# A change to a kernel

A Trainium2 kernel in raw Bass. Each change is traced through the code before it is run; then its result is given, and at the end why.

## The inputs

From the reference program:

~~~python
kernel_name = 'mk_lm_tower_d2_tok_ids1024_r4_85170c'
~~~

The reference program's inputs, by name, type and shape:

~~~text
x: int32 [8, 1024]
L0_tok_embed_table: float32 [64, 256]
L0_tok_conv_w: float32 [256, 256, 4]
L0_tok_conv_b: float32 [256]
L0_tok_norm_w: float32 [256]
L0_attn_conv_w: float32 [512, 256, 3]
L0_attn_conv_b: float32 [512]
L0_attn_in_w: float32 [512, 512]
L0_attn_in_b: float32 [512]
L0_attn_A_log: float32 [512, 16]
L0_attn_Dskip: float32 [512]
L0_attn_dt_w: float32 [512, 512]
L0_attn_dt_b: float32 [512]
L0_attn_Bp_w: float32 [16, 512]
L0_attn_Bp_b: float32 [16]
L0_attn_Cp_w: float32 [16, 512]
L0_attn_Cp_b: float32 [16]
L0_attn_out_w: float32 [256, 512]
L0_attn_out_b: float32 [256]
L0_ffn_gate_W: float32 [256, 4]
L0_ffn_gate_b: float32 [4]
L0_ffn_W1: float32 [4, 256, 256]
L0_ffn_b1: float32 [4, 256]
L0_ffn_g1: float32 [4, 256]
L0_ffn_be1: float32 [4, 256]
L0_ffn_W2: float32 [4, 256, 256]
L0_ffn_b2: float32 [4, 256]
L0_ffn_g2: float32 [4, 256]
L0_ffn_be2: float32 [4, 256]
L1_attn_W_qkv: float32 [256, 768]
L1_attn_W_o: float32 [256, 256]
L1_ffn_tile_sigs: float32 [8, 32]
L1_ffn_W: float32 [8, 256, 256]
L1_ffn_b: float32 [8, 256]
~~~

## The kernel

This version passes the check below. Parts that the changes do not touch are left out, as marked.

~~~python
from contextlib import ExitStack
import numpy as np
import concourse.bass as bass
from concourse import mybir
ALU = mybir.AluOpType
ACT = mybir.ActivationFunctionType
F32 = mybir.dt.float32
BF16 = mybir.dt.bfloat16
I32 = mybir.dt.int32
AX_X = mybir.AxisListType.X
P = 128
B = 8
S = 1024
D = 256
NT = S // P
DC = D // P
HALF = 512
NH = S // HALF
VOCAB = 64
TAPS = 4
E = 512
EC = E // P
NS = 16
K3 = 3
NE = 4
HEADS = 16
DH = 16
QUADS = HEADS // 4
TILES = 8
PDIM = 32
RMS_EPS = 1.1920929e-07
LN_EPS = 1e-05
MASKED = -1e30
class Signal:
    def __init__(self, sem, per_batch, start):
        self.sem, self.per_batch, self.start = sem, per_batch, start
    def at(self, b, n):
        return b * self.per_batch + (n + self.start)
class Chain:
    def __init__(self, eng, signal, base):
        self.eng, self.sem, self.base, self.n = eng, signal.sem, base, 0
    def step(self, ins):
        self.n += 1
        ins.then_inc(self.sem, 1)
    def settle(self):
        self.eng.wait_ge(self.sem, self.base + self.n)
MAX_GROUPS = [(i, c * HALF, min((i + 1) * P - c * HALF, HALF), (i * P) // HALF == c)
              for i in range(NT) for c in range(NH) if c * HALF < (i + 1) * P]
PROB_GROUPS = [(i, max(half * HALF, i * P), (half + 1) * HALF - max(half * HALF, i * P), i * P >= half * HALF)
               for half in range(NH) for i in range(NT) if i * P < (half + 1) * HALF]
def by_heads(groups, banks):
    units = []
    for group in groups:
        size = banks * (2 if group[2] <= HALF // 2 else 1)
        units += [(*group, tuple(range(j, j + size))) for j in range(0, 4, size)]
    return units
MAX_UNITS = by_heads(MAX_GROUPS, 1)
PROB_UNITS = by_heads(PROB_GROUPS, 2)
RAW = len(MAX_UNITS)
UNITS = len(PROB_UNITS)
HALF_UNITS = sum(t0 < HALF for i, t0, cols, diag, heads in PROB_UNITS)
SLOTS = 2
LAG = SLOTS
PROBS = 3
EARLY = 8
STACKS = 3
Q_PARTS = (0, 0, 1, 1, 0, 2)
K_PARTS = (0, 1, 0, 1, 2, 0)
STACK = DH * len(Q_PARTS)
SHIFT = 3
BIAS_ROWS = 96
PASS = 2 * NS
STEPS = NE * NT // 2
# ... lines 74 to 90 left out
FIRST = [("raw", 0, k) for k in range(RAW)] + [("rows", 0, 0)] + [("raw", 1, k) for k in range(EARLY)]
PLANS = [turn_plan(g) for g in range(QUADS)]
LAST = [("y", QUADS - 1, 1)]
SIDE = {unit: k for k, unit in enumerate(FIRST + [u for plan in PLANS for side in plan for u in side] + LAST)}
assert len(SIDE) == QUADS * (RAW + 1 + NH)
def side_bank(at):
    return 4 + at % 4 if at < RAW else at % 2
def build(nc, a, out):
    with ExitStack() as ctx:
        def sb(name, shape, dt=F32):
            return ctx.enter_context(nc.sbuf_tensor(name, shape, dt))
        def signal(name, per_batch=0, start=0):
            return Signal(ctx.enter_context(nc.semaphore(name)), per_batch, start)
        ident = sb("ident", [P, P])
# ... lines 105 to 141 left out
        xn = sb("xn", [P, NT, D])
        xT = sb("xT", [P, DC, S + 2])
        stats = sb("stats", [P, NT, 6])
        mv = sb("mv", [P, NT, 2])
        deviation = sb("deviation", [P, NT])
        rstd = sb("rstd", [P, NT])
# ... lines 148 to 155 left out
        gate = sb("gate", [P, NT, NE])
# ... lines 157 to 195 left out
        delta = buf_delta[:, :].rearrange("p (c s) -> p c s", c=EC)
        du = buf_du[:, :].rearrange("p (c s) -> p c s", c=EC)
        y = buf_y[:, :].rearrange("p (c s) -> p c s", c=EC)
        decay = buf_decay[:, :].rearrange("p (c s) -> p c s", c=EC)
        scan = buf_scan[:, :].rearrange("p (c s) -> p c s", c=4)
        drive = buf_u[:, 0:2 * S].rearrange("p (c s) -> p c s", c=2)
        c_rows = buf_u[:, 2 * S:4 * S].rearrange("p (c s) -> p c s", c=2)
# ... lines 203 to 224 left out
        qk_dram = nc.dram_tensor("qk_parts", (4, SHIFT, P, S), BF16, kind="Internal").ap()
        ps = ctx.enter_context(nc.psum_tensor("ps", [P, 8, HALF], F32))
        def heads_view(bank, cols, heads):
            if len(heads) == 2:
                return ps[:, bank:bank + 2, 0:cols]
            return ps[:, bank:bank + 2, :].rearrange("p r (h s) -> p (r h) s", h=2)[:, :, 0:cols]
        def raw_view(bank, cols, heads):
            return ps[:, bank, 0:len(heads) * (HALF // len(heads))]\
                .rearrange("p (h s) -> p h s", h=len(heads))[:, :, 0:cols]
        def probs_view(slot, cols, heads):
            if len(heads) == 2:
                return probs[:, slot, :, 0:cols]
            return probs[:, slot, :, :].rearrange("p r (h s) -> p (r h) s", h=2)[:, :, 0:cols]
        def tile_bank(i):
            return ps[:, i // 2, (i % 2) * D:(i % 2 + 1) * D]
        def span(i):
            return slice(1 + i * P, 1 + (i + 1) * P)
# ... lines 242 to 251 left out
        onehot_done = signal("onehot_done", 2)
# ... lines 253 to 258 left out
        ln_stats = signal("ln_stats", 4 * NT // 2)
        ln_dev = signal("ln_dev", 4 * NT // 2)
        ln_rstd = signal("ln_rstd", 4 * NT // 2)
        ln_norm = signal("ln_norm", 4 * NT)
# ... lines 263 to 269 left out
        sp_exp = signal("sp_exp", EC)
        sp_ln = signal("sp_ln", EC)
        delta_ready = signal("delta_ready", EC)
        du_ready = signal("du_ready", EC)
        y_init = signal("y_init", EC)
        bc_mm = signal("bc_mm", 1)
        bc_split = signal("bc_split", 1)
        b_rows_mm = signal("b_rows_mm", 2 * NS)
        c_rows_mm = signal("c_rows_mm", 2 * NS)
        c_rows_out = signal("c_rows_out", 2 * NS, start=1)
        decay_ready = signal("decay_ready", NS * EC, start=1)
        drive_ready = signal("drive_ready", NS * EC, start=1)
        scan_ready = signal("scan_ready", NS * EC, start=4)
        read_out = signal("read_out", NS * EC, start=4)
        y_added = signal("y_added", NS * EC, start=4)
        y_out = signal("y_out", EC)
        mix_mm = signal("mix_mm", NT // 2)
        gate_mm = signal("gate_mm", 1)
        gate_shift = signal("gate_shift", 1)
        gate_exp = signal("gate_exp", 1)
# ... lines 290 to 308 left out
        out_added = signal("out_added", STEPS)
# ... lines 310 to 334 left out
        routed = signal("routed", TILES, start=2)
# ... lines 336 to 349 left out
        ALL_IN = 16 * len(loads)
        def alone(eng):
            eng.sem_inc(passed.sem, 1)
# ... lines 353 to 360 left out
            def place_quad(b, g):
                for r, which in enumerate((Q_PARTS, K_PARTS)):
                    for m, t in enumerate(which):
                        src = qk_dram[2 * (g // 2) + r, t].rearrange("(q j d) s -> q d j s", q=2, j=4)[g % 2]
                        sp.dma_start(stack[g % STACKS][r][DH * m:DH * (m + 1), :, :], src).then_inc(placed[g].sem, 16)
            def place_rows(b, g):
                sp.wait_ge(side_read.sem, side_read.at(b, SIDE["rows", g, 0] + 1))
                for j in range(4):
                    sp.dma_start(stack[g % STACKS][0][STACK:STACK + SHIFT, j, :],
                                 max_rows[SHIFT * j:SHIFT * (j + 1), g % 2, :]).then_inc(rows_placed[g].sem, 16)
            def load_ids(b):
                for j in range(TAPS):
                    late = TAPS - 1 - j
                    half = slice((j % 2) * VOCAB, (j % 2 + 1) * VOCAB)
                    sp.dma_start(ids[half, j // 2, late:S],
                                 a["x"][b, 0:S - late].partition_broadcast(VOCAB)).then_inc(ids_in.sem, 16)
# ... lines 377 to 418 left out
        def _(pool):
# ... lines 420 to 430 left out
            pool.wait_ge(prep_dve.sem, PREP_DVE)
            pool.memset(ids[:, :, 0:TAPS - 1], -1).then_inc(ids_clear.sem, 1)
            with pool.Fori(0, B) as b:
                for q in range(2):
                    with pool.Fori(0, NS // 2) as m:
                        for k in range(2):
                            for j in range(2):
                                pool.wait_ge(c_rows_out.sem, c_rows_out.at(b, q * NS + k + 1) + m * 2)
                                pool.wait_ge(scan_ready.sem, scan_ready.at(b, PASS * q + 2 * k + j + 1) + m * 4)
                                nc.gpsimd.tensor_tensor(scan[:, 2 * k + j, :], scan[:, 2 * k + j, :], c_rows[:, k, :],
                                                        ALU.mult).then_inc(read_out.sem, 1)
                pool.wait_ge(mix_mm.sem, mix_mm.at(b, NT // 2))
                alone(pool)
# ... lines 444 to 481 left out
        def _(act):
# ... lines 483 to 489 left out
            def copy_turned(b, k, p):
                act.wait_ge(ln_turned.sem, ln_turned.at(b, k * 4 + p + 1))
                nc.scalar.activation(xT[:, :, 1 + 2 * P * p:1 + 2 * P * (p + 1)],
                                     ps[:, 6 + p % 2, :].rearrange("p (c s) -> p c s", c=DC),
                                     ACT.Copy).then_inc(xT_ready.sem, 1)
            def root(dst, src, scale, eps, done):
                nc.scalar.activation(dst, src, ACT.Sqrt, bias=eps[:, 0:1], scale=scale).then_inc(done.sem, 1)
            def norm_root(b, norm, p):
                tiles = slice(2 * p, 2 * p + 2)
                act.wait_ge(ln_stats.sem, ln_stats.at(b, norm * NT // 2 + p + 1))
                root(deviation[:, tiles], mv[:, tiles, 1], 1.0, ln_eps, ln_dev)
            def norm_and_turn(b, norm, k):
                for kind, p in (("root", 0), ("root", 1), ("root", 2), ("copy", 0), ("root", 3), ("copy", 1),
                                ("copy", 2), ("copy", 3)):
                    if kind == "root":
                        norm_root(b, norm, p)
                    else:
                        copy_turned(b, k, p)
            act.wait_ge(prep_dve.sem, PREP_DVE)
            with act.Fori(0, B) as b:
# ... lines 510 to 543 left out
                                             bias=1.0).then_inc(sp_ln.sem, 1)
                act.wait_ge(bc_split.sem, bc_split.at(b, 1))
                act.wait_ge(delta_ready.sem, delta_ready.at(b, EC))
                act.wait_ge(du_ready.sem, du_ready.at(b, EC))
                act.wait_ge(y_init.sem, y_init.at(b, EC))
                alone(act)
                def state_pair(q, m):
                    for k in range(2):
                        states = m * 2 + k
                        act.wait_ge(c_rows_mm.sem, c_rows_mm.at(b, q * NS + k + 1) + m * 2)
                        act.wait_ge(read_out.sem, read_out.at(b, PASS * q + 2 * k - 2) + m * 4)
                        nc.scalar.activation(c_rows[:, k, :], ps[:, 2:4, :].rearrange("p r s -> p (r s)"),
                                             ACT.Copy).then_inc(c_rows_out.sem, 1)
                        for j in range(2):
                            act.wait_ge(scan_ready.sem, scan_ready.at(b, PASS * q + 2 * k + j - 3) + m * 4)
                            alone(act)
                            c = 2 * q + j
                            nc.scalar.activation(decay[:, 2 * k + j, :], delta[:, c, :], ACT.Exp,
                                                 scale=neg_a[:, states, c:c + 1]).then_inc(decay_ready.sem, 1)
                def y_to_sbuf(q):
                    for j in range(2):
                        act.wait_ge(y_added.sem, y_added.at(b, PASS * (q + 1) - 1 + j))
                        nc.scalar.activation(y[:, 2 * q + j, :], ps[:, 4 + 2 * j:6 + 2 * j, :].rearrange("p r s -> p (r s)"),
                                             ACT.Copy).then_inc(y_out.sem, 1)
                for q in range(2):
                    state_pair(q, 0)
                    if q == 1:
                        y_to_sbuf(0)
                    with act.Fori(1, NS // 2) as m:
                        state_pair(q, m)
                y_to_sbuf(1)
                norm_and_turn(b, 1, 1)
                for k in range(STEPS + 2):
                    if k < STEPS:
                        act.wait_ge(hid_stats.sem, hid_stats.at(b, k + 1))
                        root(exp_dev[:, 0, k % 2, :], exp_mv[:, 0, k % 2, :, 1], 1.0, ln_eps, hid_dev)
                    if k == 0:
                        act.wait_ge(gate_shift.sem, gate_shift.at(b, 1))
                        nc.scalar.activation(gate[:, :, :], gate[:, :, :], ACT.Exp).then_inc(gate_exp.sem, 1)
                    if k >= 2:
                        s = k - 2
                        act.wait_ge(out_stats.sem, out_stats.at(b, s + 1))
# ... lines 586 to 594 left out
                            last = nc.scalar.activation(hid_T[:, s % 2, c, :], ps[:, 6 + s % 2, c * 2 * P:(c + 1) * 2 * P],
                                                        ACT.Relu, bias=be1[:, e, c:c + 1], scale=g1[:, e, c:c + 1])
                        last.then_inc(hid_ready.sem, 1)
                    if k == 2:
                        act.wait_ge(gate_turned.sem, gate_turned.at(b, 1))
                        nc.scalar.activation(gate_T, ps[0:NE, 4:6, :].rearrange("p r s -> p (r s)"),
                                             ACT.Copy).then_inc(gate_T_ready.sem, 1)
                norm_and_turn(b, 2, 2)
                for n in range(4):
                    act.wait_ge(qk_sum.sem, qk_sum.at(b, n + 1))
                    if n >= 2:
# ... lines 606 to 632 left out
        def _(pe):
# ... lines 634 to 670 left out
            def turn(b, k, norm):
                for p in range(NT // 2):
                    if norm is not None:
                        pe.wait_ge(ln_norm.sem, ln_norm.at(b, norm * NT + 2 * p + 2))
                    if p >= 2:
                        pe.wait_ge(xT_ready.sem, xT_ready.at(b, k * 4 + p - 1))
                    for c in range(DC):
                        for r in range(2):
                            last = nc.tensor.transpose(ps[:, 6 + p % 2, (2 * c + r) * P:(2 * c + r + 1) * P],
                                                       xn[:, 2 * p + r, c * P:(c + 1) * P], ident[:, :])
                    last.then_inc(ln_turned.sem, 1)
            with pe.Fori(0, B) as b:
                pe.wait_ge(onehot_done.sem, onehot_done.at(b, 2))
                for i in range(NT):
                    if i >= 2:
                        pe.wait_ge(tok_rot.sem, tok_rot.at(b, i - 1))
# ... lines 687 to 724 left out
                def state_rows(q, m, k):
                    states = m * 2 + k
                    pe.wait_ge(drive_ready.sem, drive_ready.at(b, PASS * q + 2 * k) + m * 4)
                    for half in range(NH):
                        last = mm(ps[:, half, :], pick_state[:, states, :],
                                  bc_parts[:, half * HALF:(half + 1) * HALF], start=True, stop=True)
                    last.then_inc(b_rows_mm.sem, 1)
                    pe.wait_ge(c_rows_out.sem, c_rows_out.at(b, q * NS + k) + m * 2)
                    for half in range(NH):
                        last = mm(ps[:, 2 + half, :], pick_state[:, states + NS, :],
                                  bc_parts[:, half * HALF:(half + 1) * HALF], start=True, stop=True)
                    last.then_inc(c_rows_mm.sem, 1)
                def add_shares(q, m, k, stop=False):
                    for j in range(2):
                        pe.wait_ge(read_out.sem, read_out.at(b, PASS * q + 2 * k + j + 1) + m * 4)
                        alone(pe)
                        for half in range(NH):
                            last = mm(ps[:, 4 + 2 * j + half, :], ident[:, :],
                                      scan[:, 2 * k + j, half * HALF:(half + 1) * HALF], start=False, stop=stop)
                        last.then_inc(y_added.sem, 1)
                def start_y(q):
                    for j in range(2):
                        for half in range(NH):
                            mm(ps[:, 4 + 2 * j + half, :], ident[:, :],
                               y[:, 2 * q + j, half * HALF:(half + 1) * HALF], start=True, stop=False)
                for q in range(2):
                    for k in range(2):
                        state_rows(q, 0, k)
                        if q == 1:
                            add_shares(0, NS // 2 - 1, k, stop=(k == 1))
                    if q == 0:
                        pe.wait_ge(y_init.sem, y_init.at(b, EC))
                    else:
                        pe.wait_ge(y_out.sem, y_out.at(b, 2))
                    alone(pe)
                    start_y(q)
                    with pe.Fori(1, NS // 2) as m:
                        for k in range(2):
                            state_rows(q, m, k)
                            add_shares(q, m - 1, k)
                pe.wait_ge(drive_ready.sem, drive_ready.at(b, NS * EC))
                pe.wait_ge(c_rows_out.sem, c_rows_out.at(b, 2 * NS))
                alone(pe)
                for p in range(NT // 2):
# ... lines 769 to 848 left out
                def project(n, bank, before):
                    if before:
                        pe.wait_ge(qk_turned.sem, qk_turned.at(b, before))
                    for m in range(4):
                        swap, half = m // 2, m % 2
                        for c in range(DC):
                            last = mm(ps[:, bank + m, :], w_qk[:, c, 2 * n + swap, :],
                                      xT[:, c, 1 + half * HALF:1 + (half + 1) * HALF],
                                      start=(c == 0), stop=(c == DC - 1))
                    last.then_inc(qk_mm.sem, 1)
# ... lines 859 to 962 left out
        def _(dve):
# ... lines 964 to 1010 left out
                    own.step(tt(bias_f, bias_f, bias_part, ALU.subtract))
                own.settle()
            assert own.n == PREP_DVE, own.n
            def layer_norm(b, k, prepare):
                for p in range(NT // 2 + 1):
                    if p < NT // 2:
                        prepare(p)
                        dve.drain()
                        for i in (2 * p, 2 * p + 1):
                            nc.vector.bn_stats(stats[:, i, :], h[:, i, :])
                        dve.drain()
                        for i in (2 * p, 2 * p + 1):
                            last = nc.vector.bn_aggr(mv[:, i, :], stats[:, i, :])
                        last.then_inc(ln_stats.sem, 1)
                    if p > 0:
                        pair = slice(2 * p - 2, 2 * p)
                        dve.wait_ge(ln_dev.sem, ln_dev.at(b, k * NT // 2 + p))
                        nc.vector.reciprocal(rstd[:, pair], deviation[:, pair]).then_inc(ln_rstd.sem, 1)
                        dve.wait_ge(ln_rstd.sem, ln_rstd.at(b, k * NT // 2 + p))
                        for i in (2 * p - 2, 2 * p - 1):
                            ts(xn[:, i, :], h[:, i, :], mv[:, i, 0:1], rstd[:, i:i + 1], ALU.subtract,
                               ALU.mult).then_inc(ln_norm.sem, 1)
            all_h = h[:, :, :].rearrange("p i n -> p (i n)")
            with dve.Fori(0, B) as b:
                dve.wait_ge(ids_in.sem, ids_in.at(b, 16 * TAPS))
                for c in range(2):
                    ts(onehot[:, c, :], ids[:, c, :], vocab_col[:, 0:1], None, ALU.is_equal)\
                        .then_inc(onehot_done.sem, 1)
                dve.wait_ge(trig_in.sem, trig_in.at(b, 16))
                for i in range(NT):
                    dve.wait_ge(tok_mm.sem, tok_mm.at(b, i + 1))
                    tt(rotated[:, i % 2, :], ps[:, i % 2, :], trig[:, i, :], ALU.mult).then_inc(tok_rot.sem, 1)
                    dve.wait_ge(tok_rot.sem, tok_rot.at(b, i + 1))
                    tt(xn[:, i, :], rotated[:, i % 2, 0:D], rotated[:, i % 2, D:2 * D],
                       ALU.add).then_inc(tok_sum.sem, 1)
                dve.wait_ge(stored.sem, stored.at(b, 0))
                alone(dve)
                def scale_tokens(p):
                    tiles = slice(2 * p, 2 * p + 2)
                    dve.wait_ge(tok_root.sem, tok_root.at(b, p + 1))
                    nc.vector.reciprocal(tok_scale[:, tiles], tok_rms[:, tiles]).then_inc(tok_rec.sem, 1)
                    dve.wait_ge(tok_rec.sem, tok_rec.at(b, p + 1))
                    for i in (2 * p, 2 * p + 1):
                        nc.vector.scalar_tensor_tensor(h[:, i, :], xn[:, i, :], tok_scale[:, i:i + 1], norm_w[:, :],
                                                       ALU.mult, ALU.mult)
                layer_norm(b, 0, scale_tokens)
                def finish_delta(c):
                    dve.wait_ge(sp_ln.sem, sp_ln.at(b, c + 1))
                    dve.wait_ge(dt_relu.sem, dt_relu.at(b, NH * (c + 1)))
                    tt(delta[:, c, :], delta[:, c, :], du[:, c, :], ALU.add).then_inc(delta_ready.sem, 1)
                    dve.wait_ge(delta_ready.sem, delta_ready.at(b, c + 1))
                    tt(du[:, c, :], delta[:, c, :], u[:, c, :], ALU.mult).then_inc(du_ready.sem, 1)
                dve.wait_ge(bc_mm.sem, bc_mm.at(b, 1))
                ts(bc_full, ps[0:2 * NS, 4:6, :].rearrange("p r s -> p (r s)"), bc_b[:, 0:1], None, ALU.add)
                dve.drain()
# ... lines 1066 to 1083 left out
                    finish_delta(c - 2)
                for c in (2, 3):
                    finish_delta(c)
                dve.wait_ge(du_ready.sem, du_ready.at(b, EC))
                dve.wait_ge(dt_mm.sem, dt_mm.at(b, EC * NH))
                dve.wait_ge(y_init.sem, y_init.at(b, EC))
                alone(dve)
                for q in range(2):
                    with dve.Fori(0, NS // 2) as m:
                        for k in range(2):
                            dve.wait_ge(b_rows_mm.sem, b_rows_mm.at(b, q * NS + k + 1) + m * 2)
                            for j in range(2):
                                dve.wait_ge(scan_ready.sem, scan_ready.at(b, PASS * q + 2 * k + j - 1) + m * 4)
                                tt(drive[:, j, :], du[:, 2 * q + j, :], ps[:, 0:2, :].rearrange("p r s -> p (r s)"),
                                   ALU.mult).then_inc(drive_ready.sem, 1)
                            for j in range(2):
                                at = PASS * q + 2 * k + j + 1
                                dve.wait_ge(y_added.sem, y_added.at(b, at - 4) + m * 4)
                                dve.wait_ge(decay_ready.sem, decay_ready.at(b, at) + m * 4)
                                dve.wait_ge(drive_ready.sem, drive_ready.at(b, at) + m * 4)
                                nc.vector.tensor_tensor_scan(scan[:, 2 * k + j, :], decay[:, 2 * k + j, :],
                                                             drive[:, j, :], 0.0, ALU.mult,
                                                             ALU.add).then_inc(scan_ready.sem, 1)
                def add_product(made):
                    def add(p):
                        dve.wait_ge(made.sem, made.at(b, p + 1))
                        tt(all_h[:, p * HALF:(p + 1) * HALF], all_h[:, p * HALF:(p + 1) * HALF], ps[:, p, :], ALU.add)
                    return add
                layer_norm(b, 1, add_product(mix_mm))
                def statistics(layer, s, made, done):
                    dve.wait_ge(made.sem, made.at(b, s + 1))
                    for r in range(2):
                        nc.vector.bn_stats(exp_bn[:, layer, s % 2, r, :],
                                           ps[:, 2 * layer + s % 2, r * D:(r + 1) * D])
                    dve.drain()
                    for r in range(2):
                        last = nc.vector.bn_aggr(exp_mv[:, layer, s % 2, r, :], exp_bn[:, layer, s % 2, r, :])
                    last.then_inc(done.sem, 1)
                def normalise(layer, s, dst, done):
                    for r in range(2):
                        last = ts(dst[:, s % 2, r, :], ps[:, 2 * layer + s % 2, r * D:(r + 1) * D],
                                  exp_mv[:, layer, s % 2, r, 0:1], exp_rstd[:, layer, s % 2, r:r + 1],
                                  ALU.subtract, ALU.mult)
                    last.then_inc(done.sem, 1)
                def expert_stage(k):
                    s = k - 2
                    if k < STEPS:
                        statistics(0, k, hid_mm, hid_stats)
                    if s >= 0:
                        statistics(1, s, out_mm, out_stats)
                    if k < STEPS:
                        if k >= 2:
                            dve.wait_ge(hid_turned.sem, hid_turned.at(b, k - 1))
                        dve.wait_ge(hid_dev.sem, hid_dev.at(b, k + 1))
                        nc.vector.reciprocal(exp_rstd[:, 0, k % 2, :], exp_dev[:, 0, k % 2, :]).then_inc(hid_rstd.sem, 1)
                        dve.wait_ge(hid_rstd.sem, hid_rstd.at(b, k + 1))
                        normalise(0, k, z1, hid_norm)
                    if s >= 0:
                        dve.wait_ge(out_dev.sem, out_dev.at(b, s + 1))
                        nc.vector.reciprocal(exp_rstd[:, 1, s % 2, :], exp_dev[:, 1, s % 2, :]).then_inc(out_rstd.sem, 1)
                        dve.wait_ge(out_rstd.sem, out_rstd.at(b, s + 1))
                        tt(exp_rstd[:, 1, s % 2, :], exp_rstd[:, 1, s % 2, :],
                           gate[:, 2 * (s % 4):2 * (s % 4) + 2, s // (NT // 2)], ALU.mult).then_inc(out_gated.sem, 1)
                        if s >= 2:
                            dve.wait_ge(out_added.sem, out_added.at(b, s - 1))
                        dve.wait_ge(out_gated.sem, out_gated.at(b, s + 1))
                        normalise(1, s, z2, out_norm)
                all_xn = xn[:, :, :].rearrange("p i n -> p (i n)")
                dve.drain()
                tt(all_h, all_h, all_xn, ALU.add)
                expert_stage(0)
                dve.wait_ge(gate_mm.sem, gate_mm.at(b, 1))
                nc.vector.tensor_copy(scores4[:, :, :], ps[:, 4, 0:NT * NE].rearrange("p (i e) -> p i e", e=NE))
                dve.drain()
                nc.vector.tensor_reduce(top[:, :], scores4[:, :, :], AX_X, ALU.max)
# ... lines 1159 to 1171 left out
                dve.drain()
                dve.wait_ge(gate_exp.sem, gate_exp.at(b, 1))
                tt(gate[:, :, :], gate[:, :, :], rank[:, :, :], ALU.mult)
                dve.drain()
# ... lines 1176 to 1178 left out
                dve.drain()
                tt(gate[:, :, :], gate[:, :, :], top[:, :].unsqueeze(2).to_broadcast([P, NT, NE]), ALU.mult)
                dve.drain().then_inc(gate_ready.sem, 1)
                for k in range(1, STEPS + 2):
                    expert_stage(k)
                    if 3 <= k < 3 + NT // 2:
                        p = k - 3
                        dve.wait_ge(be_mm.sem, be_mm.at(b, p + 1))
                        tt(all_h[:, p * HALF:(p + 1) * HALF], all_h[:, p * HALF:(p + 1) * HALF], ps[:, 4 + p % 2, :],
                           ALU.add).then_inc(be_added.sem, 1)
                def last_added(p):
                    dve.wait_ge(out_added.sem, out_added.at(b, STEPS - NT // 2 + p + 1))
                    alone(dve)
                layer_norm(b, 2, last_added)
                for n in range(4):
                    dve.wait_ge(att_in.sem, att_in.at(b, 48))
                    dve.wait_ge(qk_mm.sem, qk_mm.at(b, n + 1))
# ... lines 1196 to 1261 left out
                dve.drain()
                tt(all_h, all_h, route_b[:, :, :].rearrange("p i n -> p (i n)"), ALU.add)
                dve.drain()
                with dve.Fori(0, TILES // 2) as m:
                    for k in range(2):
                        dve.wait_ge(route_mm.sem, route_mm.at(b, k + 1) + m * 2)
                        for i in range(NT):
                            last = nc.vector.scalar_tensor_tensor(
                                h[:, i, :], ps[:, 4 * k + i // 2, (i % 2) * D:(i % 2 + 1) * D],
                                route[:, i, bass.ds(m * 2 + k, 1)], h[:, i, :], ALU.mult, ALU.add)
                        last.then_inc(routed.sem, 1)
                        dve.wait_ge(routed.sem, routed.at(b, k + 1) + m * 2)
                dve.drain().then_inc(h_final.sem, 1)
PREP_MM = K3 * DC + 5
PREP_ROUTE = 4 + 2 * TILES
PREP_DVE = PREP_ROUTE + 19
def constants():
    f32 = np.float32
    def bf16_bits(x):
        return (np.ascontiguousarray(x, f32).view(np.uint32) >> 16).astype(np.uint16)
# ... lines 1282 to 1292 left out
    both = np.concatenate([np.cos(emb), np.sin(emb) * sign], axis=1).astype(f32)
    c["c_trig"] = both.reshape(NT, P, 2 * D).transpose(1, 0, 2).copy()
    half = DH // 2
# ... lines 1296 to 1299 left out
    c["c_head_rot"] = np.tile(rows, (P // DH, 1, 1))
# ... lines 1301 to 1312 left out
    def chunks(w):
        return w.reshape(-1, P, w.shape[1]).transpose(1, 0, 2)
    def column(v):
        return v.reshape(-1, P).T
    swap = np.arange(D) ^ 1
    both = np.concatenate([np.arange(D), swap])
# ... lines 1319 to 1355 left out
def kernel(**inputs):
    import concourse.bacc as bacc
    from concourse.bass_utils import run_bass_kernel_spmd
    arrays = layouts({k: np.asarray(v) for k, v in inputs.items()})
    arrays.update(constants())
    nc = bacc.Bacc("TRN2", target_bir_lowering=False, num_devices=1)
    aps = {k: nc.dram_tensor(f"in_{k}", v.shape, mybir.dt.from_np(v.dtype), kind="ExternalInput").ap()
           for k, v in arrays.items()}
    out = nc.dram_tensor("out_h", (B, S, D), F32, kind="ExternalOutput").ap()
    build(nc, aps, out)
    r = run_bass_kernel_spmd(nc, [{f"in_{k}": v for k, v in arrays.items()}], core_ids=[0])
    return r.results[0]["out_h"]
~~~

## The check

Each version is built for the chip and then run in the instruction-level simulator with its race detector on. The run must end, and the outputs must be finite and agree with the reference within bounds. A version can fail by a data race, a semaphore race, a deadlock, NaN or inf, wrong values, a read of memory that it has not written, or a refusal by the build. The simulator fills memory that was never written with NaN and refuses most reads of bytes that still belong to an earlier tile.

## Change 1, to the kernel above

~~~diff
--- before.py
+++ after.py
@@ -270,7 +270,8 @@
         sp_exp = signal("sp_exp", EC)
         sp_ln = signal("sp_ln", EC)
         delta_ready = signal("delta_ready", EC)
-        du_ready = signal("du_ready", EC)
+        du_ready = signal("du_ready", 2)
+        du_rest = signal("du_rest", 2)
         y_init = signal("y_init", EC)
         bc_mm = signal("bc_mm", 1)
         bc_split = signal("bc_split", 1)
@@ -431,6 +432,9 @@
             pool.wait_ge(prep_dve.sem, PREP_DVE)
             pool.memset(ids[:, :, 0:TAPS - 1], -1).then_inc(ids_clear.sem, 1)
             with pool.Fori(0, B) as b:
+                for c in (2, 3):
+                    pool.wait_ge(delta_ready.sem, delta_ready.at(b, c + 1))
+                    nc.gpsimd.tensor_tensor(du[:, c, :], delta[:, c, :], u[:, c, :], ALU.mult).then_inc(du_rest.sem, 1)
                 for q in range(2):
                     with pool.Fori(0, NS // 2) as m:
                         for k in range(2):
@@ -498,9 +502,9 @@
                 tiles = slice(2 * p, 2 * p + 2)
                 act.wait_ge(ln_stats.sem, ln_stats.at(b, norm * NT // 2 + p + 1))
                 root(deviation[:, tiles], mv[:, tiles, 1], 1.0, ln_eps, ln_dev)
-            def norm_and_turn(b, norm, k):
+            def norm_and_turn(b, norm, k, begun=0):
                 for kind, p in (("root", 0), ("root", 1), ("root", 2), ("copy", 0), ("root", 3), ("copy", 1),
-                                ("copy", 2), ("copy", 3)):
+                                ("copy", 2), ("copy", 3))[begun:]:
                     if kind == "root":
                         norm_root(b, norm, p)
                     else:
@@ -544,42 +548,32 @@
                                              bias=1.0).then_inc(sp_ln.sem, 1)
                 act.wait_ge(bc_split.sem, bc_split.at(b, 1))
                 act.wait_ge(delta_ready.sem, delta_ready.at(b, EC))
-                act.wait_ge(du_ready.sem, du_ready.at(b, EC))
                 act.wait_ge(y_init.sem, y_init.at(b, EC))
                 alone(act)
                 def state_pair(q, m):
                     for k in range(2):
                         states = m * 2 + k
-                        act.wait_ge(c_rows_mm.sem, c_rows_mm.at(b, q * NS + k + 1) + m * 2)
-                        act.wait_ge(read_out.sem, read_out.at(b, PASS * q + 2 * k - 2) + m * 4)
-                        nc.scalar.activation(c_rows[:, k, :], ps[:, 2:4, :].rearrange("p r s -> p (r s)"),
-                                             ACT.Copy).then_inc(c_rows_out.sem, 1)
                         for j in range(2):
                             act.wait_ge(scan_ready.sem, scan_ready.at(b, PASS * q + 2 * k + j - 3) + m * 4)
                             alone(act)
                             c = 2 * q + j
                             nc.scalar.activation(decay[:, 2 * k + j, :], delta[:, c, :], ACT.Exp,
                                                  scale=neg_a[:, states, c:c + 1]).then_inc(decay_ready.sem, 1)
-                def y_to_sbuf(q):
-                    for j in range(2):
-                        act.wait_ge(y_added.sem, y_added.at(b, PASS * (q + 1) - 1 + j))
-                        nc.scalar.activation(y[:, 2 * q + j, :], ps[:, 4 + 2 * j:6 + 2 * j, :].rearrange("p r s -> p (r s)"),
-                                             ACT.Copy).then_inc(y_out.sem, 1)
+                        if q == 0:
+                            act.wait_ge(du_ready.sem, du_ready.at(b, 2))
+                            act.wait_ge(du_rest.sem, du_rest.at(b, 2))
+                        act.wait_ge(c_rows_mm.sem, c_rows_mm.at(b, q * NS + k + 1) + m * 2)
+                        act.wait_ge(read_out.sem, read_out.at(b, PASS * q + 2 * k - 2) + m * 4)
+                        nc.scalar.activation(c_rows[:, k, :], ps[:, 2:4, :].rearrange("p r s -> p (r s)"),
+                                             ACT.Copy).then_inc(c_rows_out.sem, 1)
                 for q in range(2):
-                    state_pair(q, 0)
-                    if q == 1:
-                        y_to_sbuf(0)
-                    with act.Fori(1, NS // 2) as m:
+                    with act.Fori(0, NS // 2) as m:
                         state_pair(q, m)
-                y_to_sbuf(1)
                 norm_and_turn(b, 1, 1)
                 for k in range(STEPS + 2):
                     if k < STEPS:
                         act.wait_ge(hid_stats.sem, hid_stats.at(b, k + 1))
                         root(exp_dev[:, 0, k % 2, :], exp_mv[:, 0, k % 2, :, 1], 1.0, ln_eps, hid_dev)
-                    if k == 0:
-                        act.wait_ge(gate_shift.sem, gate_shift.at(b, 1))
-                        nc.scalar.activation(gate[:, :, :], gate[:, :, :], ACT.Exp).then_inc(gate_exp.sem, 1)
                     if k >= 2:
                         s = k - 2
                         act.wait_ge(out_stats.sem, out_stats.at(b, s + 1))
@@ -595,11 +589,16 @@
                             last = nc.scalar.activation(hid_T[:, s % 2, c, :], ps[:, 6 + s % 2, c * 2 * P:(c + 1) * 2 * P],
                                                         ACT.Relu, bias=be1[:, e, c:c + 1], scale=g1[:, e, c:c + 1])
                         last.then_inc(hid_ready.sem, 1)
+                    if k == 1:
+                        act.wait_ge(gate_shift.sem, gate_shift.at(b, 1))
+                        nc.scalar.activation(gate[:, :, :], gate[:, :, :], ACT.Exp).then_inc(gate_exp.sem, 1)
                     if k == 2:
                         act.wait_ge(gate_turned.sem, gate_turned.at(b, 1))
                         nc.scalar.activation(gate_T, ps[0:NE, 4:6, :].rearrange("p r s -> p (r s)"),
                                              ACT.Copy).then_inc(gate_T_ready.sem, 1)
-                norm_and_turn(b, 2, 2)
+                    if k >= STEPS:
+                        norm_root(b, 2, k - STEPS)
+                norm_and_turn(b, 2, 2, begun=2)
                 for n in range(4):
                     act.wait_ge(qk_sum.sem, qk_sum.at(b, n + 1))
                     if n >= 2:
@@ -734,31 +733,25 @@
                         last = mm(ps[:, 2 + half, :], pick_state[:, states + NS, :],
                                   bc_parts[:, half * HALF:(half + 1) * HALF], start=True, stop=True)
                     last.then_inc(c_rows_mm.sem, 1)
-                def add_shares(q, m, k, stop=False):
+                def add_shares(q, m, k, start=False, stop=False):
                     for j in range(2):
                         pe.wait_ge(read_out.sem, read_out.at(b, PASS * q + 2 * k + j + 1) + m * 4)
                         alone(pe)
                         for half in range(NH):
                             last = mm(ps[:, 4 + 2 * j + half, :], ident[:, :],
-                                      scan[:, 2 * k + j, half * HALF:(half + 1) * HALF], start=False, stop=stop)
+                                      scan[:, 2 * k + j, half * HALF:(half + 1) * HALF], start=start, stop=stop)
                         last.then_inc(y_added.sem, 1)
-                def start_y(q):
-                    for j in range(2):
-                        for half in range(NH):
-                            mm(ps[:, 4 + 2 * j + half, :], ident[:, :],
-                               y[:, 2 * q + j, half * HALF:(half + 1) * HALF], start=True, stop=False)
                 for q in range(2):
                     for k in range(2):
                         state_rows(q, 0, k)
                         if q == 1:
                             add_shares(0, NS // 2 - 1, k, stop=(k == 1))
-                    if q == 0:
-                        pe.wait_ge(y_init.sem, y_init.at(b, EC))
-                    else:
+                    if q == 1:
                         pe.wait_ge(y_out.sem, y_out.at(b, 2))
-                    alone(pe)
-                    start_y(q)
-                    with pe.Fori(1, NS // 2) as m:
+                    for k in range(2):
+                        state_rows(q, 1, k)
+                        add_shares(q, 0, k, start=(k == 0))
+                    with pe.Fori(2, NS // 2) as m:
                         for k in range(2):
                             state_rows(q, m, k)
                             add_shares(q, m - 1, k)
@@ -1011,31 +1004,35 @@
                     own.step(tt(bias_f, bias_f, bias_part, ALU.subtract))
                 own.settle()
             assert own.n == PREP_DVE, own.n
+            def layer_norm_phase(b, k, prepare, p):
+                if p < NT // 2:
+                    prepare(p)
+                    dve.drain()
+                    for i in (2 * p, 2 * p + 1):
+                        nc.vector.bn_stats(stats[:, i, :], h[:, i, :])
+                    dve.drain()
+                    for i in (2 * p, 2 * p + 1):
+                        last = nc.vector.bn_aggr(mv[:, i, :], stats[:, i, :])
+                    last.then_inc(ln_stats.sem, 1)
+                if p > 0:
+                    pair = slice(2 * p - 2, 2 * p)
+                    dve.wait_ge(ln_dev.sem, ln_dev.at(b, k * NT // 2 + p))
+                    nc.vector.reciprocal(rstd[:, pair], deviation[:, pair]).then_inc(ln_rstd.sem, 1)
+                    dve.wait_ge(ln_rstd.sem, ln_rstd.at(b, k * NT // 2 + p))
+                    for i in (2 * p - 2, 2 * p - 1):
+                        ts(xn[:, i, :], h[:, i, :], mv[:, i, 0:1], rstd[:, i:i + 1], ALU.subtract,
+                           ALU.mult).then_inc(ln_norm.sem, 1)
             def layer_norm(b, k, prepare):
                 for p in range(NT // 2 + 1):
-                    if p < NT // 2:
-                        prepare(p)
-                        dve.drain()
-                        for i in (2 * p, 2 * p + 1):
-                            nc.vector.bn_stats(stats[:, i, :], h[:, i, :])
-                        dve.drain()
-                        for i in (2 * p, 2 * p + 1):
-                            last = nc.vector.bn_aggr(mv[:, i, :], stats[:, i, :])
-                        last.then_inc(ln_stats.sem, 1)
-                    if p > 0:
-                        pair = slice(2 * p - 2, 2 * p)
-                        dve.wait_ge(ln_dev.sem, ln_dev.at(b, k * NT // 2 + p))
-                        nc.vector.reciprocal(rstd[:, pair], deviation[:, pair]).then_inc(ln_rstd.sem, 1)
-                        dve.wait_ge(ln_rstd.sem, ln_rstd.at(b, k * NT // 2 + p))
-                        for i in (2 * p - 2, 2 * p - 1):
-                            ts(xn[:, i, :], h[:, i, :], mv[:, i, 0:1], rstd[:, i:i + 1], ALU.subtract,
-                               ALU.mult).then_inc(ln_norm.sem, 1)
+                    layer_norm_phase(b, k, prepare, p)
             all_h = h[:, :, :].rearrange("p i n -> p (i n)")
-            with dve.Fori(0, B) as b:
+            def match_words(b):
                 dve.wait_ge(ids_in.sem, ids_in.at(b, 16 * TAPS))
                 for c in range(2):
                     ts(onehot[:, c, :], ids[:, c, :], vocab_col[:, 0:1], None, ALU.is_equal)\
                         .then_inc(onehot_done.sem, 1)
+            match_words(0)
+            with dve.Fori(0, B) as b:
                 dve.wait_ge(trig_in.sem, trig_in.at(b, 16))
                 for i in range(NT):
                     dve.wait_ge(tok_mm.sem, tok_mm.at(b, i + 1))
@@ -1058,8 +1055,9 @@
                     dve.wait_ge(sp_ln.sem, sp_ln.at(b, c + 1))
                     dve.wait_ge(dt_relu.sem, dt_relu.at(b, NH * (c + 1)))
                     tt(delta[:, c, :], delta[:, c, :], du[:, c, :], ALU.add).then_inc(delta_ready.sem, 1)
-                    dve.wait_ge(delta_ready.sem, delta_ready.at(b, c + 1))
-                    tt(du[:, c, :], delta[:, c, :], u[:, c, :], ALU.mult).then_inc(du_ready.sem, 1)
+                    if c < 2:
+                        dve.wait_ge(delta_ready.sem, delta_ready.at(b, c + 1))
+                        tt(du[:, c, :], delta[:, c, :], u[:, c, :], ALU.mult).then_inc(du_ready.sem, 1)
                 dve.wait_ge(bc_mm.sem, bc_mm.at(b, 1))
                 ts(bc_full, ps[0:2 * NS, 4:6, :].rearrange("p r s -> p (r s)"), bc_b[:, 0:1], None, ALU.add)
                 dve.drain()
@@ -1084,26 +1082,37 @@
                     finish_delta(c - 2)
                 for c in (2, 3):
                     finish_delta(c)
-                dve.wait_ge(du_ready.sem, du_ready.at(b, EC))
+                dve.wait_ge(du_ready.sem, du_ready.at(b, 2))
                 dve.wait_ge(dt_mm.sem, dt_mm.at(b, EC * NH))
                 dve.wait_ge(y_init.sem, y_init.at(b, EC))
                 alone(dve)
+                def state_pair(q, m):
+                    for k in range(2):
+                        dve.wait_ge(b_rows_mm.sem, b_rows_mm.at(b, q * NS + k + 1) + m * 2)
+                        for j in range(2):
+                            dve.wait_ge(scan_ready.sem, scan_ready.at(b, PASS * q + 2 * k + j - 1) + m * 4)
+                            tt(drive[:, j, :], du[:, 2 * q + j, :], ps[:, 0:2, :].rearrange("p r s -> p (r s)"),
+                               ALU.mult).then_inc(drive_ready.sem, 1)
+                        for j in range(2):
+                            at = PASS * q + 2 * k + j + 1
+                            dve.wait_ge(y_added.sem, y_added.at(b, at - 4) + m * 4)
+                            dve.wait_ge(decay_ready.sem, decay_ready.at(b, at) + m * 4)
+                            dve.wait_ge(drive_ready.sem, drive_ready.at(b, at) + m * 4)
+                            nc.vector.tensor_tensor_scan(scan[:, 2 * k + j, :], decay[:, 2 * k + j, :],
+                                                         drive[:, j, :], 0.0, ALU.mult,
+                                                         ALU.add).then_inc(scan_ready.sem, 1)
+                def complete_y(q):
+                    for j in range(2):
+                        dve.wait_ge(y_added.sem, y_added.at(b, PASS * (q + 1) - 1 + j))
+                        tt(y[:, 2 * q + j, :], y[:, 2 * q + j, :],
+                           ps[:, 4 + 2 * j:6 + 2 * j, :].rearrange("p r s -> p (r s)"), ALU.add).then_inc(y_out.sem, 1)
                 for q in range(2):
-                    with dve.Fori(0, NS // 2) as m:
-                        for k in range(2):
-                            dve.wait_ge(b_rows_mm.sem, b_rows_mm.at(b, q * NS + k + 1) + m * 2)
-                            for j in range(2):
-                                dve.wait_ge(scan_ready.sem, scan_ready.at(b, PASS * q + 2 * k + j - 1) + m * 4)
-                                tt(drive[:, j, :], du[:, 2 * q + j, :], ps[:, 0:2, :].rearrange("p r s -> p (r s)"),
-                                   ALU.mult).then_inc(drive_ready.sem, 1)
-                            for j in range(2):
-                                at = PASS * q + 2 * k + j + 1
-                                dve.wait_ge(y_added.sem, y_added.at(b, at - 4) + m * 4)
-                                dve.wait_ge(decay_ready.sem, decay_ready.at(b, at) + m * 4)
-                                dve.wait_ge(drive_ready.sem, drive_ready.at(b, at) + m * 4)
-                                nc.vector.tensor_tensor_scan(scan[:, 2 * k + j, :], decay[:, 2 * k + j, :],
-                                                             drive[:, j, :], 0.0, ALU.mult,
-                                                             ALU.add).then_inc(scan_ready.sem, 1)
+                    state_pair(q, 0)
+                    if q == 1:
+                        complete_y(0)
+                    with dve.Fori(1, NS // 2) as m:
+                        state_pair(q, m)
+                complete_y(1)
                 def add_product(made):
                     def add(p):
                         dve.wait_ge(made.sem, made.at(b, p + 1))
@@ -1152,6 +1161,7 @@
                 dve.drain()
                 tt(all_h, all_h, all_xn, ALU.add)
                 expert_stage(0)
+                expert_stage(1)
                 dve.wait_ge(gate_mm.sem, gate_mm.at(b, 1))
                 nc.vector.tensor_copy(scores4[:, :, :], ps[:, 4, 0:NT * NE].rearrange("p (i e) -> p i e", e=NE))
                 dve.drain()
@@ -1179,17 +1189,20 @@
                 dve.drain()
                 tt(gate[:, :, :], gate[:, :, :], top[:, :].unsqueeze(2).to_broadcast([P, NT, NE]), ALU.mult)
                 dve.drain().then_inc(gate_ready.sem, 1)
-                for k in range(1, STEPS + 2):
+                def last_added(p):
+                    dve.wait_ge(out_added.sem, out_added.at(b, STEPS - NT // 2 + p + 1))
+                    alone(dve)
+                for k in range(2, STEPS + 2):
                     expert_stage(k)
                     if 3 <= k < 3 + NT // 2:
                         p = k - 3
                         dve.wait_ge(be_mm.sem, be_mm.at(b, p + 1))
                         tt(all_h[:, p * HALF:(p + 1) * HALF], all_h[:, p * HALF:(p + 1) * HALF], ps[:, 4 + p % 2, :],
                            ALU.add).then_inc(be_added.sem, 1)
-                def last_added(p):
-                    dve.wait_ge(out_added.sem, out_added.at(b, STEPS - NT // 2 + p + 1))
-                    alone(dve)
-                layer_norm(b, 2, last_added)
+                    if k >= STEPS:
+                        layer_norm_phase(b, 2, last_added, k - STEPS)
+                for p in range(2, NT // 2 + 1):
+                    layer_norm_phase(b, 2, last_added, p)
                 for n in range(4):
                     dve.wait_ge(att_in.sem, att_in.at(b, 48))
                     dve.wait_ge(qk_mm.sem, qk_mm.at(b, n + 1))
@@ -1262,6 +1275,7 @@
                 dve.drain()
                 tt(all_h, all_h, route_b[:, :, :].rearrange("p i n -> p (i n)"), ALU.add)
                 dve.drain()
+                match_words(b + 1)
                 with dve.Fori(0, TILES // 2) as m:
                     for k in range(2):
                         dve.wait_ge(route_mm.sem, route_mm.at(b, k + 1) + m * 2)
~~~

### Trace

1. The hunks, in order:
 - `du_ready` becomes 2 per batch; `du_rest` (2 per batch) is new.
 - Pool computes `du[:, 2..3]`.
 - `norm_and_turn` gains `begun`.
 - ACT writes `decay` before `c_rows`, waits `du_ready`/`du_rest` in pass 0, and loses `y_to_sbuf`.
 - ACT's gate Exp moves to k=1, and norm roots 0 and 1 move to k=16, 17.
 - PE drops `start_y`; `add_shares` gains `start`; banks 4-7.
 - DVE gets `layer_norm_phase`, `match_words`, `complete_y` and a peeled pair 0.
 - `expert_stage(1)` precedes the gate; phases 0 and 1 of norm 2 join stages 16 and 17.
 - `match_words(b + 1)` goes before the routing loop.

2. Pool product. Can it read an unfinished `delta` or `u`? It waits `delta_ready.at(b, c + 1)`: 3, then 4. That increment sits on the `tt` writing `delta[:, c]`, which also last reads old `du[:, c]`. The delta chain waits on `sp_ln` and `dt_relu`. The lines producing `u` are left out; by the old code DVE could use `u` right after the same delta. Both inputs and the output are SBUF, legal for GpSimd.

3. Overwrite of `u`. Going by `buf_u`, `drive` takes columns 0:2S and `c_rows` 2S:4S, so chunks 2 and 3 of `u` lie under `c_rows`. ACT's first `c_rows` write follows `du_rest.at(b, 2)`, both Pool products complete. DVE's `drive` write follows `du_ready.at(b, 2)` and touches only chunks 0 and 1. `y_init` is still awaited by both. `decay` is now written before `du_rest`, but `buf_decay` is separate from `buf_delta`, `buf_u` and `buf_du`.

4. Who orders DVE's pass 1 read of `du[:, 2..3]` after Pool's write? DVE has no direct `du_rest` wait. At q=0, m=1, k=0 the scan waits `y_added.at(b, 5 - 4)`: share 1 of this batch. PE issued it after `read_out` 1, Pool's multiply waited `c_rows_out` 1, and ACT wrote that after `du_rest` 2. The chain reaches DVE long before q=1.

5. ACT's reordered pair. Values include starts.
 - m=0, k=0: decay waits n=-3, -2, giving 1 and 2 with start 4. For k=1 they are 3 and 4, so no new scan is needed.
 - m=1, k=0: n=1, the first scan, which reads that slot.
 - m=7, k=1, q=1: n = 32+2-3+28 = 59; slot 2 was last scanned at n=59.
 - `c_rows[:, k]` waits `read_out` 2k-2+4m; at m=1, k=0 that is 2, both reads of state 0.

 Can the order close a cycle? Scan 1 needs decay 1, drive 1 and old `y_added`; none needs `c_rows`. Pool then needs `c_rows` 0, which needs PE rows 0 and the two Pool products. PE's second C rows wait for the first `c_rows_out`, which ACT issues before its second pair. Progress exists.

6. PE accumulation. Pass 0 issues rows (0,0), (0,1), rows (1,0), shares (0,0) with `start=True`, rows (1,1), shares (0,1) with `start=False`. Does a start clear another open group? Each `(j, half)` has its own bank, 4 to 7, and the PSUM page of the Trainium skill has a start clear only its bank. m=2..7 then add shares 1..6, and share 7 comes at pass 1's beginning. The last pass 1 share is in left-out lines; the old protocol had it there too, and the visible call passes `stop` by keyword.

7. Banks 4-7 at the first start. The removed `y_init` wait protected `y` reads and bank readers. Shares now wait `read_out` 1, after scan 1, after DVE waited `y_init`, `dt_mm` and finished its `delta` work, which awaited the ACT readers. DVE's `bc_full` read is earlier on DVE and drained.

8. Pass change. PE: rows (1,0,0), shares 29 and 30, rows (1,0,1) needing drive 34, shares 31 and 32, then `y_out` 2. DVE's pair (1,0): k=0 drives 33, 34 precede its scans, which need shares 29 and 30; k=1 needs shares 31 and 32. `complete_y(0)` waits 31 for banks 4-5 and 32 for banks 6-7, then increments `y_out` twice. At 31, PE can only be writing 6-7. Next, PE's rows (1,1,0) need drive 36, done in DVE's peeled pair. No deadlock, no bank conflict.

9. Values of y. Previously PE seeded `y` through the identity and ACT copied the sum. Now the bank holds only the shares, and DVE adds them to `y` in place. `y_init` orders the base; one PSUM input only, fp32. Every `y[:, c]` is added once: 0, 1 after pass 0, 2, 3 after pass 1 with shares 63 and 64. The consumer's `y_out` count stays 4.

10. Gate move. DVE runs stages 0 and 1, then the gate. Stage 1 needs `hid_mm` 2 and `hid_dev` 2; ACT at k=1 does its root before awaiting `gate_shift`. The `k % 2` buffers for stages 0 and 1 differ. ACT copies `hid_T` before the gate Exp, needing a turn of z1 from stage 0. PE's exact order is left out; a gate transpose before hidden product 1 would hang, and the printed ACT order places the turned gate at k=2.

11. Norm 2 early phases. k=16: DVE stage 16 handles s=14, and ACT issues its out root before `norm_root(b, 2, 0)`. Phase 0 waits `out_added` 13, the last addition into pair 0 (s=12), whose z2 came at k=14. Phase 1 at k=17 waits 14 (s=13), signals `ln_stats` 10, then waits `ln_dev` 9, given by ACT at k=16. `[begun:]` with 2 leaves root 2, copy 0, root 3, copies 1, 2, 3: no root repeats or is missing. The early `xn` writes follow `tt(all_h, all_h, all_xn, ALU.add)`; `hid` products read `xT`.

12. `match_words(b + 1)`. Onehot of batch b was read by PE before `tok_mm`, which DVE awaited, so the overwrite is ordered. DVE now needs `ids_in` for b+1 before routing ends, and at b=7 for batch 8. Does SP supply them? Its calls of `load_ids`, the x layout and any alias of `onehot` are left out. `load_ids(b)` is a parameterised helper beside a Pool-wide `ids` preset, which suits a load before the loop plus a load of b+1, but the printed lines do not prove it. If SP loaded only 8 batches, the last wait would hang.

13. Weighing. The printed handshakes close. The riskiest new access is DVE's pass 1 read of Pool's `du`, closed by ACT's `du_rest` wait ahead of `c_rows` plus the scan's `y_added` wait. The remaining danger is a hang at `match_words(b + 1)` for b=7, resting on unseen SP lines. The forecast is a pass.

Verdict before the run: it passes the check (chance of passing: 72 in 100).

### Result

The version failed with a data race.

~~~text
PsumBankConflict: PSUM bank conflict (core 0): PE WRITE(ps) and the earlier DVE READ(ps) both use PSUM bank 0, partitions 0-31, and nothing orders them: the earlier instruction is DVE instruction #884 and engine PE is only synchronized with DVE instructions through #882.
Prior Instruction I-6739 : DVE TensorScalarPtr out=[dt.float32@h_set+256:[[2048, 128], [1, 256]]] in=[dt.float32@ps_set+256:[[4096, 128], [1, 256]], dt.float32@route_set:R[DVE_tmp_6744][[64, 128], [1, 1]], dt.float32@h_set+256:[[2048, 128], [1, 256]]] op0=AluOpType.mult reverse0=False op1=AluOpType.add reverse1=False apply_transpose=False is_tensor_scalar_addr=False is_scalar_tensor_tensor=True is_tensor_tensor_scan=False negate_second_output=False 
Current Instruction I-1740 :  PE Matmult wait:S[onehot_done]>=R[PE_tmp_1737] out=[dt.float32@ps_set:[[4096, 128], [1, 512]]] in=[dt.bfloat16@table_set:[[3072, 128], [1, 512]], dt.bfloat16@buf_y_set:[[8192, 128], [1, 128]]] start_tensor_calc=True stop_tensor_calc=False tile_size=(128, 128) tile_position=(0, 0) 
~~~

## Trying a fix

The message sets PE I-1740, the token matmul that waits `onehot_done`, against DVE I-6739 (#884), routing's read of `ps` bank 0 into `h[:, 1, :]`. PE is synchronized with DVE only through #882. `match_words(b + 1)` now stands before the routing loop, so `onehot_done` no longer implies that routing has ended. Tokens 0 and 1 write banks 0 and 1 with no other wait; from token 2 on, `tok_rot` puts PE behind DVE's whole routing loop. Routing reads banks 0-3 at k=0, last in its seventh tile; the #882 bound likely comes from PE's own wait for the sixth. PE must wait for the previous batch's seventh `routed`: 8(b-1)+7+2 = 8b+1, which is `routed.at(b, -1)`. Putting the wait on PE keeps `match_words` early. No other printed hunk moves `onehot_done`.

~~~diff
--- before.py
+++ after.py
@@ -681,4 +681,5 @@
             with pe.Fori(0, B) as b:
                 pe.wait_ge(onehot_done.sem, onehot_done.at(b, 2))
+                pe.wait_ge(routed.sem, routed.at(b, -1))
                 for i in range(NT):
                     if i >= 2:
~~~

The seventh `routed` follows the last k=0 reads, so banks 0 and 1 are free for tokens 0 and 1. In batch 0 the wait asks for 1; DVE's own first `routed` wait of 3 after one increment shows that two are given beforehand. The eighth increment follows the counted seventh on DVE, so the count is safe. DVE's routing needs no next-batch matmul, so no cycle arises. The main remaining risk is `ids_in` for batch 8, resting on unprinted SP lines. Chance of passing: 86 in 100.

The patched version passed the check.

The run confirms the cause and the patch; the patched version was not run on a chip. The patch cures the fault: the seventh `routed` comes after DVE's last reads of banks 0 and 1, and `match_words(b + 1)` stays early. It gives up only the overlap of the first two token products with routing up to that tile. The run ended, so the `ids_in` wait for batch 8 is met. "with no other wait" rests partly on left-out PE lines.

## Why change 1 failed

Before the change, `onehot_done` for a batch was raised at the top of DVE's loop, after the previous batch's routing, whose every tile ends in a `routed` wait. So `pe.wait_ge(onehot_done.sem, onehot_done.at(b, 2))` also told PE that the banks had been read.

The Trainium skill's PSUM page gives the rule: a TensorE write meeting a VectorE read in one bank and quadrant raises `PSUM_COLLISION`. A chip would be harmed where the two meet in time, and also where the matmul overwrites bank 0 before routing has read it (not run).

The trace in hindsight. Step 12 went wrong by what it left unasked. It wrote, rightly as far as the onehot buffer goes, "Onehot of batch b was read by PE before `tok_mm`, which DVE awaited, so the overwrite is ordered" and asked of PE only whether it had finished with the old buffer. It never asked what PE does once its wait for the next batch is met.

The printed code pointed to it. PE's loop opens with that wait alone, and its `tok_rot` wait begins only at `i >= 2`, while DVE reads the token products from `ps[:, i % 2, :]`, banks that routing also reads.

Step 12's other suspicion, a hang on batch 8's `ids_in`, is not borne out: the patched version keeps `match_words(b + 1)` and its run ends. Step 13's "The printed handshakes close" is false, and its claim that the remaining danger is a hang, and its forecast of a pass, fall with it. The counts in steps 5, 8 and 11 recount correctly.

To carry over. When a semaphore increment is moved earlier across reads of a buffer, here PSUM banks, list what its waiter does next and check that each write into what those reads use is still ordered after them in some other way.
